# A change to a kernel

A Trainium2 kernel in raw Bass. Each change is traced through the code before it is run; then its result is given, and at the end why.

## The inputs

The reference program's inputs, by name, type and shape:

~~~text
x: float32 [1250, 1024]
src: int32 [20000]
dst: int32 [20000]
edge_type_8: int32 [20000]
L0_gnn_rms_w: float32 [1024]
L0_gnn_W_down: float32 [1024, 256]
L0_gnn_Wl: float32 [256, 256]
L0_gnn_Wr: float32 [256, 256]
L0_gnn_att: float32 [4, 64]
L0_gnn_W_up: float32 [256, 1024]
L1_gnn_W: float32 [1024, 1024]
L1_gnn_a: float32 [1, 2048]
L2_gnn_weight: float32 [8, 1024, 1024]
L2_gnn_root: float32 [1024, 1024]
L2_gnn_bias: float32 [1024]
L2_gnn_w_gate: float32 [2048, 1024]
L2_gnn_b_gate: float32 [1024]
L3_gnn_W: float32 [1024, 1024]
L3_gnn_b: float32 [1024]
~~~

## The kernel

This version passes the check below. Parts that the changes do not touch are left out, as marked.

~~~python
import concourse.bass as bass
from concourse import mybir
from contextlib import ExitStack
F32 = mybir.dt.float32
F32R = mybir.dt.float32r
F16 = mybir.dt.float16
I32 = mybir.dt.int32
ALU = mybir.AluOpType
ACT = mybir.ActivationFunctionType
AX = mybir.AxisListType
P = 128
N = 1250
D = 1024
E = 20000
NT = -(-N // P)
NP = NT * P
TAIL = N - (NT - 1) * P
KD = D // P
HALF = 512
R = 8
HID, H, DH = 256, 4, 64
HK = HID // P
EP = 125
EC = E // EP
G = 4
CH = EC // G
CE = G * P
# ... lines 28 to 31 left out
LN_EPS = 1e-5
class Phase(ExitStack):
    def __init__(self, nc):
        super().__init__()
        self.nc, self.sems = nc, []
        self.callback(self.clear)
    def sem(self, name):
        self.sems.append(self.nc.alloc_semaphore(name))
        return self.sems[-1]
    def clear(self):
        self.nc.clear_and_free_semaphores(self.sems)
        self.nc.all_engine_barrier()
class Count:
    def __init__(self, sem):
        self.sem, self.n = sem, 0
    def up(self, instruction, by=1):
        instruction.then_inc(self.sem, by)
        self.n += by
        return self.n
class LayerNormRelu:
    def __init__(self, ctx, nc, tag, ps, src_tiles=None):
        def sem(name):
            return ctx.sem(f"{tag}_{name}")
        def sb(name, shape, dt):
            return ctx.enter_context(nc.sbuf_tensor(f"{tag}_{name}", shape, dt))
        self.nc, self.ps = nc, ps
        self.h = sb("h", [P, 2, D], F32)
        self.hi = sb("hi", [P, 2, KD, P], F32R)
        self.lo = sb("lo", [P, 2, KD, P], F32R)
        self.h_ready = sem("h_ready")
# ... lines 62 to 68 left out
        for half in range(2):
# ... lines 70 to 75 left out
    def part_hi(self, act, b):
        for half in range(2):
            act.wait_ge(self.turned, 2 * b + half + 1)
            if b >= 2 and half == 0:
                act.wait_ge(self.used, b - 1)
            self.nc.scalar.activation(self.hi[:, b % 2, 4 * half:4 * half + 4, :].rearrange("p k n -> p (k n)"),
                                      self.ps[2 * (b % 2) + half][:, :], ACT.Copy).then_inc(self.hi_ready, 1)
    def part_lo(self, dve, b):
        for half in range(2):
            dve.wait_ge(self.hi_ready, 2 * b + half + 1)
            self.nc.vector.tensor_tensor(self.lo[:, b % 2, 4 * half:4 * half + 4, :].rearrange("p k n -> p (k n)"),
# ... lines 87 to 97 stand in the diff
                    last = self.nc.tensor.matmul(bank[:, 0:n], a[:, b % 2, k, :], w[:, k, c:c + n],
# ... lines 99 to 140 stand in the diff
            return ctx.sem(f"{tag}_{name}")
        self.nc, self.dram, self.width = nc, dram, width
        self.stage = ctx.enter_context(nc.sbuf_tensor(f"{tag}_stage", [P, 2, width], F32))
        self.hi = ctx.enter_context(nc.sbuf_tensor(f"{tag}_hi", [P, KD, width], F32R))
        self.lo = ctx.enter_context(nc.sbuf_tensor(f"{tag}_lo", [P, KD, width], F32R))
        self.loaded = [sem("loaded0"), sem("loaded1")]
        self.hi_out = sem("hi_out")
        self.lo_out = sem("lo_out")
    def load(self, sp):
        for k in range(KD):
            if k >= 2:
                sp.wait_ge(self.lo_out, k - 1)
            sp.dma_start(self.stage[:, k % 2, :], self.dram[k * P:(k + 1) * P, :]).then_inc(self.loaded[k % 2], 16)
    def part_hi(self, act, k):
        act.wait_ge(self.loaded[k % 2], 16 * (k // 2 + 1))
        self.nc.scalar.activation(self.hi[:, k, :], self.stage[:, k % 2, :], ACT.Copy).then_inc(self.hi_out, 1)
    def part_lo(self, dve, k):
        dve.wait_ge(self.hi_out, k + 1)
        self.nc.vector.tensor_tensor(self.lo[:, k, :], self.stage[:, k % 2, :], self.hi[:, k, :].bitcast(F32),
# ... lines 160 to 166 stand in the diff
        def sem(name):
# ... lines 168 to 174 stand in the diff
        wlr_hi, wlr_lo = sb("wlr_hi", [P, HK, 2 * HID], F32R), sb("wlr_lo", [P, HK, 2 * HID], F32R)
        att = sb("att", [P, HID])
        zero = sb("zero", [P, 6400])
        sumsq, meansq, rroot, rrms = sb("sumsq", [P, NT]), sb("meansq", [P, NT]), sb("rroot", [P, NT]), sb("rrms", [P, NT])
        sq = sb("sq", [P, D])
# ... lines 180 to 195 left out
        mult = [sb(f"mult{q}", [P, G]) for q in range(2)]
# ... lines 197 to 206 left out
        s_x = [sem(f"x_in{i}") for i in range(NT)]
        s_w, s_edges, s_rms = sem("w_in"), sem("edges_in"), sem("rms_in")
        s_xtail = sem("x_tail_zero")
        s_zero, s_cleared = sem("zero_ready"), [sem("pairs_cleared"), sem("typed_cleared")]
# ... lines 211 to 221 left out
        s_free, s_landed, s_begun = sem("gathered_read"), sem("puts_landed"), sem("gather_begun")
# ... lines 223 to 228 stand in the diff
            for b in range(NT):
                rows = P if b < NT - 1 else TAIL
                if b == NT - 1:
                    sp.wait_ge(s_xtail, 1)
                sp.dma_start(X[0:rows, b, :], a["x"][b * P:b * P + rows, :]).then_inc(s_x[b], 16)
            with nc.allow_non_contiguous_dma(reason="1024 scales, one per partition and tile"):
                sp.dma_start(rms[:, :], a["L0_gnn_rms_w"].rearrange("(k p) -> p k", p=P)).then_inc(s_rms, 16)
            wd.load(sp)
            for j, w in enumerate(("L0_gnn_Wl", "L0_gnn_Wr")):
                sp.dma_start(wlr[:, :, j * HID:(j + 1) * HID], a[w].rearrange("(k p) n -> p k n", p=P)).then_inc(s_w, 16)
            sp.dma_start(att[:, :], row_broadcast(a["L0_gnn_att"].rearrange("h d -> (h d)"), HID)).then_inc(s_w, 16)
            for b in range(NT):
# ... lines 241 to 246 stand in the diff
            nc.gpsimd.iota(slot_i[:, :], pattern=[[P, G]], base=0, channel_multiplier=1).then_inc(s_iota, 1)
            pool.wait_ge(s_cleared[0], 16 * (NP * NP * PAY // (P * 6400) + 1))
            pool.wait_ge(s_selfidx, 1)
            for b in range(NT):
                pool.wait_ge(s_self, b + 1)
                pool.indirect_dma_start(out=pairs[:, :], out_offset=bass.IndirectOffsetOnAxis(ap=self_idx[:, b:b + 1], axis=0),
                                        in_=self_pay[:, b, :], in_offset=None, compute_op=ALU.add).then_inc(s_put, 16)
# ... lines 254 to 257 left out
            def gather(i, u):
# ... lines 259 to 261 left out
                for j in range(G):
                    pool.indirect_dma_start(out=gl[u][:, j, :], out_offset=None, in_=xl_dram[:, :],
                                            in_offset=bass.IndirectOffsetOnAxis(ap=idx_s[u][:, j:j + 1], axis=0)).then_inc(s_gl[u], 16)
                    pool.indirect_dma_start(out=gr[u][:, j, :], out_offset=None, in_=xr_dram[:, :],
                                            in_offset=bass.IndirectOffsetOnAxis(ap=idx_d[u][:, j:j + 1], axis=0)).then_inc(s_gr[u], 16)
# ... lines 267 to 282 left out
            pool.wait_ge(s_put, CH * G * 16 + 16 * NT)
            pool.wait_ge(s_cleared[1], 16 * (R * NP * NP // (P * 6400) + 1))
        @block.scalar
        def _(act):
            for name, tile in (("src", src), ("dst", dst), ("edge_type_8", typ)):
                act.wait_ge(s_xtail, 2)
# ... lines 289 to 307 stand in the diff
                    act.wait_ge(ln.h_ready, b + 1)
                    nc.scalar.activation(sq[:, :], ln.h[:, b % 2, :], ACT.Square, accum_out=sumsq[:, b:b + 1]).then_inc(s_ss, 1)
                    ln.part_hi(act, b)
                    act.wait_ge(s_ms, b + 1)
                    nc.scalar.activation(rroot[:, b:b + 1], meansq[:, b:b + 1], ACT.Sqrt).then_inc(s_rr, 1)
                if b >= 1:
# ... lines 314 to 318 left out
                    nc.scalar.activation(xd[:, c % 2, :], ps[4][:, 0:HID], ACT.Copy, scale=rrms[:, c:c + 1]).then_inc(s_xd, 1)
# ... lines 320 to 338 left out
        def _(dve):
            chain = Count(s_chain)
            def link(ins):
                chain.up(ins)
                dve.wait_ge(s_chain, chain.n)
# ... lines 344 to 346 left out
                last = nc.vector.memset(tile[:, :], 0)
# ... lines 348 to 353 stand in the diff
                nc.vector.tensor_scalar(wd.stage[:, k % 2, :], wd.stage[:, k % 2, :], rms[:, k:k + 1], None, ALU.mult).then_inc(s_rms_done, 1)
# ... lines 355 to 361 stand in the diff
            nc.vector.tensor_copy(self_idx[:, :], node_f[:, :]).then_inc(s_selfidx, 1)
            link(nc.vector.tensor_copy(slot[:, :], slot_i[:, :]))
            link(nc.vector.tensor_scalar(live[:, :], slot[:, 0:1], float(EP), None, ALU.is_lt))
            link(nc.vector.tensor_scalar(spill[0][:, :], slot[:, :], float(NP * NP), None, ALU.add))
            link(nc.vector.tensor_scalar(spill[1][:, :], slot[:, :], float(R * NP * NP), None, ALU.add))
# ... lines 367 to 454 left out
        def _(pe):
# ... lines 456 to 480 left out
            with pe.Fori(0, CH) as i:
# ... lines 482 to 488 left out
                for q in range(2):
                    pe.wait_ge(s_eq, 2 * i + q + 3)
                    for j in range(G):
                        for g in range(G):
                            nc.tensor.matmul(ps[2 + q][:, j:j + 1], eq[q][:, g, j * P:(j + 1) * P],
# ... lines 494 to 500 stand in the diff
        def sem(name):
            return ctx.sem("p_" + name)
# ... lines 503 to 512 left out
        wu, wu_hi, wu_lo = sb("wu", [P, HK, D]), sb("wu_hi", [P, HK, D], F32R), sb("wu_lo", [P, HK, D], F32R)
        s_row = [sem("row_in0"), sem("row_in1")]
        s_w, s_whi, s_wlo = sem("wu_in"), sem("wu_hi_out"), sem("wu_lo_out")
        s_cnt, s_cntout = sem("cnt_ready"), [sem("cnt_out0"), sem("cnt_out1")]
        s_row_free = sem("row_read")
        s_chain, s_top, s_neg, s_exp, s_pc = sem("v_chain"), sem("top_ready"), sem("neg_ready"), sem("exp_ready"), sem("pc_ready")
# ... lines 519 to 525 stand in the diff
        CUTS = [(0, 4), (4, 4), (8, 2)]
        @block.sync
        def _(sp):
            sp.dma_start(wu[:, :, :], a["L0_gnn_W_up"].rearrange("(k p) n -> p k n", p=P)).then_inc(s_w, 16)
# ... lines 530 to 536 left out
            sp.wait_ge(s_cnt, NT)
# ... lines 538 to 553 stand in the diff
            def link(ins):
                chain.up(ins)
                dve.wait_ge(s_chain, chain.n)
            def up_add(b):
                dve.wait_ge(s_up, b + 1)
# ... lines 559 to 564 stand in the diff
                link(nc.vector.tensor_scalar_add(den[:, :].unsqueeze(2), sums[:, :, DH:DH + 1], 1e-16))
                link(nc.vector.reciprocal(iden[:, :], den[:, :]))
                nc.vector.tensor_tensor(agg[:, :].rearrange("p (h d) -> p h d", d=DH), sums[:, :, 0:DH],
                                        iden[:, :].unsqueeze(2).to_broadcast([P, H, DH]), ALU.mult).then_inc(s_norm, 1)
# ... lines 569 to 637 left out
        def _(pe):
# ... lines 639 to 671 left out
            for n in range(NT * H):
                turn_p(n)
                if n >= 1:
                    weigh(n - 1)
                    if n % H == 1 and n > H:
# ... lines 677 to 686 stand in the diff
        block = ctx.enter_context(nc.Block())
        @block.sync
        def _(sp):
            w.load(sp)
            f.sync(sp)
        @block.gpsimd
        def _(pool):
# ... lines 694 to 720 stand in the diff
            f.vector_end(dve)
# ... lines 722 to 734 stand in the diff
        self.make(ctx)
# ... lines 736 to 745 left out
    def scalar(self, act, b):
        pass
    def vector(self, dve, b):
# ... lines 749 to 755 stand in the diff
            def sem(name):
                return ctx.sem("a_" + name)
            self.vec = ctx.enter_context(nc.sbuf_tensor("a_vec", [P, 2 * D], F32))
            self.prod = ctx.enter_context(nc.sbuf_tensor("a_prod", [P, D], F32))
            self.vec_in, self.chain = sem("vec_in"), sem("v_chain")
        def sync(self, sp):
            sp.dma_start(self.vec[:, :], row_broadcast(a_row, 2 * D)).then_inc(self.vec_in, 16)
        def scalar(self, act, b):
            act.wait_ge(self.ln.used, b + 1)
            for n in range(2):
                last = nc.scalar.activation(h1[:, b, n * HALF:(n + 1) * HALF], self.bank(b, n)[:, :], ACT.Copy)
            last.then_inc(self.done, 1)
        def vector(self, dve, b):
            if b == 0:
                dve.wait_ge(self.vec_in, 16)
            dve.wait_ge(self.done, b + 1)
            for j, out in enumerate((al, ar)):
                if 2 * b + j > 0:
                    dve.wait_ge(self.chain, 2 * b + j)
                nc.vector.tensor_tensor_reduce(out=self.prod[:, :], in0=h1[:, b, :], in1=self.vec[:, j * D:(j + 1) * D], scale=1.0, scalar=0.0,
# ... lines 776 to 783 stand in the diff
        def sem(name):
            return ctx.sem("q_" + name)
# ... lines 786 to 792 left out
        neg, pos, en = sb("neg", [P, 2, D]), sb("pos", [P, 2, D]), sb("en", [P, 2, D])
        s_p = [sem(f"p_in{u}") for u in range(2)]
        s_deg, s_root, s_dinv = sem("deg_done"), sem("deg_root"), sem("dinv_ready")
# ... lines 796 to 802 stand in the diff
            for k in range(NT):
                sp.dma_start(p[:, k, :], t["counts"][k * P:(k + 1) * P, :]).then_inc(s_p[k // 5], 16)
            for b in range(NT):
# ... lines 806 to 811 stand in the diff
# ... lines 812 to 815 left out
            nc.scalar.activation(root[:, :], ps[3][:, 0:NT], ACT.Sqrt).then_inc(s_root, 1)
            for k in range(NT):
# ... lines 818 to 820 left out
                nc.scalar.activation(ex[:, k % 2, :], u2[:, k % 2, :], ACT.Exp, scale=-1.0).then_inc(s_ex, 1)
# ... lines 822 to 827 left out
        def _(dve):
            chain = Count(s_chain)
            def link(ins):
                chain.up(ins)
                dve.wait_ge(s_chain, chain.n)
# ... lines 833 to 846 left out
            def start(b):
# ... lines 848 to 855 left out
                for n in range(2):
                    last = nc.vector.tensor_scalar(pos[:, b % 2, n * HALF:(n + 1) * HALF], ps[2 * (b % 2) + n][:, :], irs[:, b:b + 1], 0.0, ALU.mult, ALU.max)
                last.then_inc(s_bank, 1)
            def end(b):
                dve.wait_ge(s_bank, b + 1)
# ... lines 861 to 866 stand in the diff
# ... lines 867 to 869 left out
        def _(pe):
# ... lines 871 to 881 left out
            for b in range(NT):
                if b >= 2:
                    pe.wait_ge(s_bank, b - 1)
                for k in range(NT):
# ... lines 886 to 888 left out
                    for n in range(2):
# ... lines 890 to 896 stand in the diff
                return ctx.sem("g_" + name)
            self.bias = ctx.enter_context(nc.sbuf_tensor("g_bias", [P, D], F32))
            self.z = ctx.enter_context(nc.sbuf_tensor("g_z", [P, 2, D], F32))
            self.bias_in, self.h_out, self.z_out = sem("bias_in"), [sem("h_out0"), sem("h_out1")], [sem("z_out0"), sem("z_out1")]
            self.h_hi, self.h_lo = sem("h16_hi"), sem("h16_lo")
        def sync(self, sp):
            sp.dma_start(self.bias[:, :], row_broadcast(a["L2_gnn_b_gate"], D)).then_inc(self.bias_in, 16)
            for b in range(NT + 1):
                if b < NT:
                    sp.wait_ge(self.ln.h_ready, b + 1)
                    sp.dma_start(t["h2"][b * P:(b + 1) * P, :], self.ln.h[:, b % 2, :]).then_inc(self.h_out[b % 2], 16)
                if b >= 1:
                    sp.wait_ge(self.done, b)
# ... lines 910 to 913 left out
        def gpsimd(self, pool):
            for b in range(NT):
                pool.wait_ge(self.ln.h_ready, b + 1)
                nc.gpsimd.tensor_copy(h16[:, 0, b, :], self.ln.h[:, b % 2, :]).then_inc(self.h_hi, 1)
                pool.wait_ge(self.h_hi, b + 1)
                nc.gpsimd.tensor_tensor(h16[:, 1, b, :], self.ln.h[:, b % 2, :], h16[:, 0, b, :], ALU.subtract).then_inc(self.h_lo, 1)
# ... lines 920 to 923 left out
        def vector(self, dve, b):
            if b == 0:
                dve.wait_ge(self.bias_in, 16)
            if b >= 2:
                dve.wait_ge(self.z_out[b % 2], 16 * (b // 2))
            dve.wait_ge(self.ln.used, b + 1)
# ... lines 930 to 937 stand in the diff
            self.bias_in = ctx.sem("o_bias_in")
        def sync(self, sp):
            sp.dma_start(self.bias[:, :], row_broadcast(a["L2_gnn_bias"], D)).then_inc(self.bias_in, 16)
        def vector(self, dve, b):
            if b == 0:
                dve.wait_ge(self.bias_in, 16)
            dve.wait_ge(self.ln.used, b + 1)
            for n in range(2):
                last = nc.vector.tensor_tensor(X[:, b, n * HALF:(n + 1) * HALF], self.bank(b, n)[:, :], self.bias[:, n * HALF:(n + 1) * HALF], ALU.add)
# ... lines 947 to 953 stand in the diff
            return ctx.enter_context(nc.sbuf_tensor("r_" + name, shape, dt))
        def sem(name):
            return ctx.sem("r_" + name)
# ... lines 957 to 962 left out
        w_hi, w_lo = sb("w_hi", [P, KD, D], F32R), sb("w_lo", [P, KD, D], F32R)
# ... lines 964 to 974 left out
        weight = a["L2_gnn_weight"]
        block = ctx.enter_context(nc.Block())
        @block.gpsimd
        def _(pool):
            def load(r, c, n, u, wait=True):
                c0, cw = DCH[c]
                if wait:
                    pool.wait_ge(s_cread, n - 1)
                    nc.gpsimd.sem_inc(s_begun, 1)
                src = table[bass.ds(r, 1)] if not isinstance(r, int) else table[r:r + 1]
                pool.dma_start(c16[u][:, :, 0:cw], src.rearrange("r p k n -> (r p) k n")[:, :, c0:c0 + cw]).then_inc(c_in[u], 16)
# ... lines 986 to 991 left out
        def _(sp):
            def load(r, k, wait=True):
                if wait:
                    sp.wait_ge(s_wlo, r * KD + (k - 1))
                w = weight[bass.ds(r, 1)] if not isinstance(r, int) else weight[r:r + 1]
                sp.dma_start(stage[:, k % 2, :], w.rearrange("r (k p) n -> k (r p) n", p=P)[k]).then_inc(w_in[k % 2], 16)
            for k in range(KD):
                load(0, k, k >= 2)
            with sp.Fori(1, R) as r:
                for k in range(KD):
                    load(r, k)
# ... lines 1003 to 1054 left out
        def _(pe):
# ... lines 1056 to 1094 left out
            def half(r, par):
# ... lines 1096 to 1101 left out
            body(1, 1, False)
# ... lines 1103 to 1109 stand in the diff
        def sem(name):
            return ctx.sem("z_" + name)
        w = Weights(ctx, nc, "zw", a["L2_gnn_w_gate"][0:D, :])
        hi, lo = sb("hi", [P, 2, KD, P], F32R), sb("lo", [P, 2, KD, P], F32R)
        th = sb("th", [P, 2, D])
        ins = {n: sb(n, [P, 2, D]) for n in ("zx", "h2", "x2")}
        arrived = [sem("in0"), sem("in1")]
        s_turn, s_hi, s_lo, s_mm, s_th, s_z, s_x, s_out = (sem(n) for n in (
            "turned", "hi_out", "lo_out", "product_done", "tanh_ready", "z_ready", "x_ready", "x_out"))
        s_chain = sem("v_chain")
        block = ctx.enter_context(nc.Block())
        @block.sync
        def _(sp):
            w.load(sp)
            for b in range(NT):
                if b >= 2:
                    sp.wait_ge(s_x, b - 1)
                for n in ins:
                    sp.dma_start(ins[n][:, b % 2, :], t[n][b * P:(b + 1) * P, :]).then_inc(arrived[b % 2], 16)
            for b in range(NT):
                sp.wait_ge(s_x, b + 1)
                sp.dma_start(t["x3"][b * P:(b + 1) * P, :], X[:, b, :]).then_inc(s_out, 16)
# ... lines 1132 to 1141 stand in the diff
                    nc.scalar.activation(hi[:, b % 2, 4 * n:4 * n + 4, :].rearrange("p k n -> p (k n)"), ps[2 * (b % 2) + n][:, :], ACT.Copy).then_inc(s_hi, 1)
                if b >= 2:
                    act.wait_ge(s_x, b - 1)
                nc.scalar.activation(th[:, b % 2, :], X[:, b, :], ACT.Tanh).then_inc(s_th, 1)
        @block.vector
        def _(dve):
            chain = Count(s_chain)
            def link(ins_):
                chain.up(ins_)
                dve.wait_ge(s_chain, chain.n)
            def lows(b):
                for n in range(2):
# ... lines 1154 to 1164 stand in the diff
                    zx, h2, x2 = (ins[n][:, u, :] for n in ("zx", "h2", "x2"))
                    dve.wait_ge(arrived[u], 48 * (c // 2 + 1))
                    dve.wait_ge(s_mm, c + 1)
                    for n in range(2):
                        cut = slice(n * HALF, (n + 1) * HALF)
                        last = nc.vector.tensor_tensor(zx[:, cut], ps[4 + 2 * u + n][:, :], zx[:, cut], ALU.add)
                    chain.up(last)
# ... lines 1172 to 1174 left out
                    link(nc.vector.tensor_tensor(th[:, u, :], th[:, u, :], h2, ALU.subtract))
# ... lines 1176 to 1181 stand in the diff
                for n in range(2):
                    if b >= 2:
                        pe.wait_ge(s_lo, 2 * (b - 2) + n + 1)
                    for k in range(4):
# ... lines 1186 to 1212 stand in the diff
        s_in, s_bias = [sem("w_in0"), sem("w_in1")], sem("bias_in")
        s_turn, s_hi, s_lo, s_done, s_chain = sem("w_turned"), sem("w_hi_out"), sem("w_lo_out"), sem("read"), sem("v_chain")
        block = ctx.enter_context(nc.Block())
        @block.sync
        def _(sp):
            for o in range(KD):
                if o >= 2:
                    sp.wait_ge(s_turn, 2 * (o - 1))
                sp.dma_start(stage[:, o % 2, :], a["L3_gnn_W"][o * P:(o + 1) * P, :]).then_inc(s_in[o % 2], 16)
# ... lines 1222 to 1228 stand in the diff
                nc.scalar.activation(w_hi[:, 4 * n:4 * n + 4, o * P:(o + 1) * P], ps[4 + g % 4][:, :].rearrange("p (k n) -> p k n", n=P), ACT.Copy).then_inc(s_hi, 1)
            for b in range(NT):
                act_h(nc, act, ln, X, st, b)
# ... lines 1232 to 1238 stand in the diff
                nc.vector.tensor_tensor(w_lo[:, 4 * n:4 * n + 4, o * P:(o + 1) * P], ps[4 + g % 4][:, :].rearrange("p (k n) -> p k n", n=P),
                                        w_hi[:, 4 * n:4 * n + 4, o * P:(o + 1) * P].bitcast(F32), ALU.subtract).then_inc(s_lo, 1)
# ... lines 1241 to 1272 left out
def spread_phase(nc, a, t, cst, X, ps, dinv, out):
    with Phase(nc) as ctx:
        def sb(name, shape, dt=F32):
            return ctx.enter_context(nc.sbuf_tensor("f_" + name, shape, dt))
        def sem(name):
            return ctx.sem("f_" + name)
# ... lines 1279 to 1283 left out
        s_x, s_mm, s_add, s_out = [sem("x_in0"), sem("x_in1")], sem("sums_done"), sem("x_added"), sem("out")
        block = ctx.enter_context(nc.Block())
        @block.gpsimd
        def _(pool):
            for k in range(NT):
                pool.dma_start(c[:, k, :], t["counts"][k * P:(k + 1) * P, :]).then_inc(s_c[k], 16)
        @block.scalar
        def _(act):
            for k in range(NT):
                nc.scalar.activation(y_hi[:, k, :], X[:, k, :], ACT.Copy).then_inc(s_hi, 1)
# ... lines 1294 to 1335 left out
        block = ctx.enter_context(nc.Block())
# ... lines 1337 to 1347 left out
        def _(dve):
            nc.vector.memset(cst["weigh"][:, 0:1], 1.0)
            nc.vector.memset(cst["weigh"][:, 1:2], 1.0 + LATER)
            nc.vector.memset(cst["weigh"][:, 2:3], LATER)
            nc.vector.memset(cst["ones"][:, :], 1.0)
            nc.vector.memset(cst["ones16"][:, :], 1.0)
def gnn_kernel(nc, a, out, stop=None):
    t = {"xl": nc.dram_tensor("t_xl", [NP, HID], F32, kind="Internal").ap(),
         "xr": nc.dram_tensor("t_xr", [NP, HID], F32, kind="Internal").ap(),
         "pairs": nc.dram_tensor("t_pairs", [NP * NP + CE, PAY], F32, kind="Internal").ap(),
         "typed": nc.dram_tensor("t_typed", [R * NP * NP + CE, 1], F32, kind="Internal").ap(),
         "counts": nc.dram_tensor("t_counts", [NP, NP], F32, kind="Internal").ap()}
    for n in ("x2", "x3", "h2", "zx"):
        t[n] = nc.dram_tensor("t_" + n, [NP, D], F32, kind="Internal").ap()
    with Phase(nc) as ctx:
        def sb(name, shape, dt=F32):
            return ctx.enter_context(nc.sbuf_tensor(name, shape, dt))
        ps = [ctx.enter_context(nc.psum_tensor(f"bank{i}", [P, HALF], F32)) for i in range(8)]
        cst = {"ident": sb("ident", [P, P]), "tri": sb("tri", [P, P], F16), "weigh": sb("weigh", [P, 4], F16),
               "ones": sb("ones", [P, 2]), "ones16": sb("ones16", [P, 2], F16)}
# ... lines 1368 to 1391 stand in the diff
def kernel(**inputs):
# ... lines 1393 to 1406 left out
~~~

## The check

Each version is built for the chip and then run in the instruction-level simulator with its race detector on. The run must end, and the outputs must be finite and agree with the reference within bounds. A version can fail by a data race, a semaphore race, a deadlock, NaN or inf, wrong values, a read of memory that it has not written, or a refusal by the build. The simulator fills memory that was never written with NaN and refuses most reads of bytes that still belong to an earlier tile.

## Change 1, to the kernel above

~~~diff
--- before.py
+++ after.py
@@ -87,11 +87,13 @@
                                          self.ps[2 * (b % 2) + half][:, :],
                                          self.hi[:, b % 2, 4 * half:4 * half + 4, :].rearrange("p k n -> p (k n)").bitcast(F32),
                                          ALU.subtract).then_inc(self.lo_ready, 1)
-    def product(self, pe, b, w_hi, w_lo, banks, width=D):
+    def product(self, pe, b, w_hi, w_lo, banks, width=D, w_ready=None):
         cuts = [(c, min(HALF, width - c)) for c in range(0, width, HALF)]
         for k in range(KD):
             if k % 4 == 0:
                 pe.wait_ge(self.lo_ready, 2 * b + k // 4 + 1)
+            if w_ready is not None and b == 0:
+                pe.wait_ge(w_ready, k + 1)
             for a, w, first, end in ((self.hi, w_hi, k == 0, False), (self.hi, w_lo, False, False),
                                      (self.lo, w_hi, False, k == KD - 1)):
                 for bank, (c, n) in zip(banks, cuts):
@@ -99,42 +101,35 @@
                                                  start=first, stop=end)
         last.then_inc(self.used, 1)
         return last
-def norm_stats(nc, ctx, tag):
-    def sb(name, shape, dt=F32):
-        return ctx.enter_context(nc.sbuf_tensor(f"{tag}_{name}", shape, dt))
-    s = {"parts": sb("parts", [P, NT, 2, 6]), "mv": sb("mv", [P, NT, 2]), "var": sb("var", [P, NT]),
-         "std": sb("std", [P, NT]), "rstd": sb("rstd", [P, NT]), "shift": sb("shift", [P, NT])}
-    for name in ("stat", "std_ready", "norm_ready"):
-        s["s_" + name] = ctx.sem(f"{tag}_{name}")
-    return s
-def dve_stats(nc, dve, X, s, wait_tile=None):
-    stat = Count(s["s_stat"])
-    for b in range(NT):
-        if wait_tile is not None:
-            wait_tile(b)
-        for half in range(2):
-            stat.up(nc.vector.bn_stats(s["parts"][:, b, half, :], X[:, b, half * HALF:(half + 1) * HALF]))
-    for b in range(NT):
-        dve.wait_ge(stat.sem, 2 * b + 2)
-        nc.vector.bn_aggr(s["mv"][:, b, :], s["parts"][:, b, :, :].rearrange("p a c -> p (a c)")).then_inc(stat.sem, 1)
-        stat.n += 1
-    dve.wait_ge(stat.sem, stat.n)
-    stat.up(nc.vector.tensor_scalar_add(s["var"][:, :], s["mv"][:, :, 1], LN_EPS))
-    dve.wait_ge(s["s_std_ready"], 1)
-    stat.up(nc.vector.reciprocal(s["rstd"][:, :], s["std"][:, :]))
-    dve.wait_ge(stat.sem, stat.n)
-    nc.vector.scalar_tensor_tensor(out=s["shift"][:, :], in0=s["mv"][:, :, 0], scalar=-1.0, in1=s["rstd"][:, :],
-                                   op0=ALU.mult, op1=ALU.mult).then_inc(s["s_norm_ready"], 1)
-STATS = 3 * NT + 1
-def act_std(nc, act, s):
-    act.wait_ge(s["s_stat"], STATS)
-    nc.scalar.activation(s["std"][:, :], s["var"][:, :], ACT.Sqrt).then_inc(s["s_std_ready"], 1)
-    act.wait_ge(s["s_norm_ready"], 1)
+class Norm:
+    def __init__(self, nc, sb):
+        self.nc = nc
+        self.parts, self.mv = sb("parts", [P, NT, 2, 6]), sb("mv", [P, NT, 2])
+        self.var, self.std = sb("var", [P, NT]), sb("std", [P, NT])
+        self.rstd, self.shift = sb("rstd", [P, NT]), sb("shift", [P, NT])
+    def begin(self, ctx, tag):
+        self.s_var, self.s_std = ctx.sem(tag + "_var"), ctx.sem(tag + "_std")
+        self.s_rstd, self.s_ready = ctx.sem(tag + "_rstd"), ctx.sem(tag + "_norm_ready")
+    def tile(self, X, b, link):
+        self.nc.vector.bn_stats(self.parts[:, b, 0, :], X[:, b, 0:HALF])
+        link(self.nc.vector.bn_stats(self.parts[:, b, 1, :], X[:, b, HALF:D]))
+        link(self.nc.vector.bn_aggr(self.mv[:, b, :], self.parts[:, b, :, :].rearrange("p a c -> p (a c)")))
+    def vector(self, dve):
+        self.nc.vector.tensor_scalar_add(self.var[:, :], self.mv[:, :, 1], LN_EPS).then_inc(self.s_var, 1)
+        dve.wait_ge(self.s_std, 1)
+        self.nc.vector.reciprocal(self.rstd[:, :], self.std[:, :]).then_inc(self.s_rstd, 1)
+        dve.wait_ge(self.s_rstd, 1)
+        self.nc.vector.scalar_tensor_tensor(out=self.shift[:, :], in0=self.mv[:, :, 0], scalar=-1.0, in1=self.rstd[:, :],
+                                            op0=ALU.mult, op1=ALU.mult).then_inc(self.s_ready, 1)
+    def scalar(self, act):
+        act.wait_ge(self.s_var, 1)
+        self.nc.scalar.activation(self.std[:, :], self.var[:, :], ACT.Sqrt).then_inc(self.s_std, 1)
+        act.wait_ge(self.s_ready, 1)
 def act_h(nc, act, ln, X, s, b):
     if b >= 2:
         act.wait_ge(ln.turned, 2 * (b - 2) + 2)
-    nc.scalar.activation(ln.h[:, b % 2, :], X[:, b, :], ACT.Relu, bias=s["shift"][:, b:b + 1],
-                         scale=s["rstd"][:, b:b + 1]).then_inc(ln.h_ready, 1)
+    nc.scalar.activation(ln.h[:, b % 2, :], X[:, b, :], ACT.Relu, bias=s.shift[:, b:b + 1],
+                         scale=s.rstd[:, b:b + 1]).then_inc(ln.h_ready, 1)
 class Weights:
     def __init__(self, ctx, nc, tag, dram, width=D):
         def sem(name):
@@ -160,7 +155,7 @@
                                      ALU.subtract).then_inc(self.lo_out, 1)
 def row_broadcast(dram_row, width):
     return dram_row.rearrange("(a n) -> a n", a=1).to_broadcast([P, width])
-def edge_phase(nc, a, t, cst, X, ps, keep):
+def edge_phase(nc, a, t, cst, X, ps, keep, st):
     with Phase(nc) as ctx:
         def sb(name, shape, dt=F32):
             return ctx.enter_context(nc.sbuf_tensor("e_" + name, shape, dt))
@@ -168,7 +163,7 @@
             return ctx.sem("e_" + name)
         ident, tri, ones_w = cst["ident"], cst["tri"], cst["weigh"]
         ln = LayerNormRelu(ctx, nc, "n0", ps)
-        st = norm_stats(nc, ctx, "s0")
+        st.begin(ctx, "s0")
         wd = Weights(ctx, nc, "wd", a["L0_gnn_W_down"], HID)
         rms = sb("rms", [P, KD])
         wlr = sb("wlr", [P, HK, 2 * HID])
@@ -223,6 +218,14 @@
         xl_dram, xr_dram, pairs, typed = t["xl"], t["xr"], t["pairs"], t["typed"]
         keep_xl, mult8, idx8 = keep["xl"], keep["mult8"], keep["idx8"]
         n_zero = [(pairs, NP * NP * PAY), (typed, R * NP * NP)]
+        def clear(eng, q):
+            tab, size = n_zero[q]
+            w = tab.shape[1]
+            flat = tab[0:size // w, :].rearrange("a b -> (a b)").rearrange("(c p n) -> c p n", p=P, n=6400)
+            for c in range(flat.shape[0]):
+                eng.dma_start(flat[c], zero[:, :]).then_inc(s_cleared[q], 16)
+            eng.dma_start(tab[size // w:size // w + CE, :].rearrange("(p n) w -> p (n w)", p=P),
+                          zero[:, 0:CE * w // P]).then_inc(s_cleared[q], 16)
         block = ctx.enter_context(nc.Block())
         @block.sync
         def _(sp):
@@ -241,6 +244,7 @@
                 sp.wait_ge(s_xl, b + 1)
                 sp.dma_start(xl_dram[b * P:(b + 1) * P, :], xlr[:, b % 2, 0:HID]).then_inc(s_tab[b % 2], 16)
                 sp.dma_start(xr_dram[b * P:(b + 1) * P, :], xlr[:, b % 2, HID:2 * HID]).then_inc(s_tab[b % 2], 16)
+            clear(sp, 1)
         @block.gpsimd
         def _(pool):
             nc.gpsimd.iota(node_i[:, :], pattern=[[P, NT]], base=0, channel_multiplier=1).then_inc(s_iota, 1)
@@ -289,19 +293,15 @@
                 act.dma_start(tile[0:EP, 0:EC], a[name].rearrange("(p c) -> p c", c=EC)).then_inc(s_edges, 16)
             act.wait_ge(s_zero, 1)
             act.wait_ge(s_x[NT - 1], 16)
-            for (tab, size), s_zeroed in zip(n_zero, s_cleared):
-                tail = tab[size // tab.shape[1]:size // tab.shape[1] + CE, :].rearrange("(p n) w -> p (n w)", p=P)
-                act.dma_start(tail, zero[:, 0:CE * tab.shape[1] // P]).then_inc(s_zeroed, 16)
-                flat = tab[0:size // tab.shape[1], :].rearrange("a b -> (a b)").rearrange("(c p n) -> c p n", p=P, n=6400)
-                for c in range(flat.shape[0]):
-                    act.dma_start(flat[c], zero[:, :]).then_inc(s_zeroed, 16)
+            act.wait_ge(s_w, 48)
+            clear(act, 0)
             act.wait_ge(s_rms, 16)
             for k in range(KD):
                 act.wait_ge(s_rms_done, k + 1)
                 nc.scalar.activation(wd.hi[:, k, :], wd.stage[:, k % 2, :], ACT.Copy).then_inc(wd.hi_out, 1)
             act.wait_ge(s_w, 48)
             nc.scalar.activation(wlr_hi[:, :, :], wlr[:, :, :], ACT.Copy).then_inc(s_wl_hi, 1)
-            act_std(nc, act, st)
+            st.scalar(act)
             for b in range(NT + 1):
                 if b < NT:
                     act_h(nc, act, ln, X, st, b)
@@ -348,6 +348,9 @@
             link(last)
             nc.vector.sem_inc(s_xtail, 1)
             nc.vector.memset(zero[:, :], 0.0).then_inc(s_zero, 1)
+            for b in range(NT):
+                dve.wait_ge(s_x[b], 16)
+                st.tile(X, b, link)
             dve.wait_ge(s_rms, 16)
             for k in range(KD):
                 dve.wait_ge(wd.loaded[k % 2], 16 * (k // 2 + 1))
@@ -355,7 +358,7 @@
                 wd.part_lo(dve, k)
             dve.wait_ge(s_wl_hi, 1)
             nc.vector.tensor_tensor(wlr_lo[:, :, :], wlr[:, :, :], wlr_hi[:, :, :].bitcast(F32), ALU.subtract).then_inc(s_wl_lo, 1)
-            dve_stats(nc, dve, X, st, lambda b: dve.wait_ge(s_x[b], 16))
+            st.vector(dve)
             dve.wait_ge(s_iota, 2)
             link(nc.vector.tensor_copy(node_f[:, :], node_i[:, :]))
             link(nc.vector.tensor_scalar(node_f[:, :], node_f[:, :], float(NP + 1), None, ALU.mult))
@@ -494,7 +497,7 @@
                                              ones_w[:, (1 if g < j else 0):(2 if g < j else 1)], start=(g == 0), stop=False)
                         last = nc.tensor.matmul(ps[2 + q][:, j:j + 1], eqd[q][:, j, :], ones_w[:, 2:3], start=False, stop=True)
                     last.then_inc(s_mult, 1)
-def pair_phase(nc, a, t, cst, X, ps, keep):
+def pair_phase(nc, a, t, cst, X, ps, keep, st):
     with Phase(nc) as ctx:
         def sb(name, shape, dt=F32):
             return ctx.enter_context(nc.sbuf_tensor("p_" + name, shape, dt))
@@ -519,7 +522,6 @@
         s_turn, s_pT, s_head = sem("p_turned"), sem("pT_ready"), sem("head_done")
         s_norm, s_aggT, s_ahi, s_alo, s_up, s_xadd = (sem(n) for n in (
             "agg_normed", "agg_turned", "agg_hi_out", "agg_lo_out", "up_done", "x_added"))
-        s_typed = sem("typed_put")
         rows_dram, counts, typed = t["pairs"], t["counts"], t["typed"]
         keep_xl, mult8, idx8 = keep["xl"], keep["mult8"], keep["idx8"]
         block = ctx.enter_context(nc.Block())
@@ -538,16 +540,6 @@
             sp.dma_start(counts[(NT - 1) * P:NT * P, :], cnt[(NT - 1) % 2][:, :]).then_inc(s_cntout[(NT - 1) % 2], 16)
             for u in range(2):
                 sp.wait_ge(s_cntout[u], 16 * (NT // 2))
-        @block.gpsimd
-        def _(pool):
-            for c in range(CH):
-                if c >= 1:
-                    pool.wait_ge(s_typed, 16 * G * c)
-                for j in range(G):
-                    e = c * G + j
-                    pool.indirect_dma_start(out=typed[:, :], out_offset=bass.IndirectOffsetOnAxis(ap=idx8[:, e:e + 1], axis=0),
-                                            in_=mult8[:, e:e + 1], in_offset=None, compute_op=ALU.add).then_inc(s_typed, 16)
-            pool.wait_ge(s_typed, 16 * G * CH)
         @block.vector
         def _(dve):
             chain = Count(s_chain)
@@ -559,6 +551,8 @@
                 for n in range(2):
                     last = nc.vector.tensor_tensor(X[:, b, n * HALF:(n + 1) * HALF], X[:, b, n * HALF:(n + 1) * HALF], ps[6 + n][:, :], ALU.add)
                 last.then_inc(s_xadd, 1)
+                dve.wait_ge(s_xadd, b + 1)
+                st.tile(X, b, link)
             def finish(b):
                 dve.wait_ge(s_head, H * (b + 1))
                 sums = ps[4][:, 0:H * (DH + 2)].rearrange("p (h d) -> p h d", d=DH + 2)
@@ -677,10 +671,11 @@
                         turn_up(n // H - 1)
             weigh(NT * H - 1)
             turn_up(NT - 1)
-def product_phase(nc, a, t, cst, X, ps, tag, weight, finish):
+def product_phase(nc, a, t, cst, X, ps, st, tag, weight, finish, new_norm=True):
     with Phase(nc) as ctx:
         ln = LayerNormRelu(ctx, nc, tag, ps)
-        st = norm_stats(nc, ctx, tag + "s")
+        if new_norm:
+            st.begin(ctx, tag + "s")
         w = Weights(ctx, nc, tag + "w", weight)
         done = ctx.sem(tag + "_read")
         f = finish(ctx, ln, done)
@@ -694,27 +689,32 @@
             f.gpsimd(pool)
         @block.scalar
         def _(act):
-            w.part_hi(act, 0)
-            w.part_hi(act, 1)
-            act_std(nc, act, st)
-            for k in range(2, KD):
-                w.part_hi(act, k)
+            if new_norm:
+                st.scalar(act)
             for b in range(NT + 1):
                 if b < NT:
                     f.before_h(act, b)
                     act_h(nc, act, ln, X, st, b)
-                    ln.part_hi(act, b)
+                    if b == 0:
+                        for k in range(KD):
+                            w.part_hi(act, k)
+                            if k == 1:
+                                ln.part_hi(act, b)
+                    else:
+                        ln.part_hi(act, b)
                 if b >= 1:
                     f.scalar(act, b - 1)
         @block.vector
         def _(dve):
-            w.part_lo(dve, 0)
-            w.part_lo(dve, 1)
-            dve_stats(nc, dve, X, st)
-            for k in range(2, KD):
-                w.part_lo(dve, k)
+            if new_norm:
+                st.vector(dve)
             for b in range(NT + 1):
-                if b < NT:
+                if b == 0:
+                    for k in range(KD):
+                        w.part_lo(dve, k)
+                        if k == 1:
+                            ln.part_lo(dve, b)
+                elif b < NT:
                     ln.part_lo(dve, b)
                 if b >= 1:
                     f.vector(dve, b - 1)
@@ -722,13 +722,12 @@
         @block.tensor
         def _(pe):
             ln.turn(pe, cst["ident"][:, :], 0)
-            pe.wait_ge(w.lo_out, KD)
             for b in range(NT):
                 if b + 1 < NT:
                     ln.turn(pe, cst["ident"][:, :], b + 1)
                 if b >= 2:
                     pe.wait_ge(done, b - 1)
-                ln.product(pe, b, w.hi, w.lo, [ps[4 + 2 * (b % 2)], ps[5 + 2 * (b % 2)]])
+                ln.product(pe, b, w.hi, w.lo, [ps[4 + 2 * (b % 2)], ps[5 + 2 * (b % 2)]], w_ready=w.lo_out)
 class Finish:
     def __init__(self, nc, ctx, ln, done, ps, X):
         self.nc, self.ln, self.done, self.ps, self.X = nc, ln, done, ps, X
@@ -749,7 +748,7 @@
         pass
     def vector_end(self, dve):
         pass
-def attention_phase(nc, a, t, cst, X, ps, h1, al, ar):
+def attention_phase(nc, a, t, cst, X, ps, st, h1, al, ar):
     a_row = a["L1_gnn_a"].rearrange("a n -> (a n)")
     class F(Finish):
         def make(self, ctx):
@@ -776,8 +775,8 @@
                                                op0=ALU.mult, op1=ALU.add, accum_out=out[:, b:b + 1]).then_inc(self.chain, 1)
         def vector_end(self, dve):
             dve.wait_ge(self.chain, 2 * NT)
-    product_phase(nc, a, t, cst, X, ps, "a1", a["L1_gnn_W"], lambda ctx, ln, done: F(nc, ctx, ln, done, ps, X))
-def neighbour_phase(nc, a, t, cst, X, ps, h1, al, ar, dinv):
+    product_phase(nc, a, t, cst, X, ps, st, "a1", a["L1_gnn_W"], lambda ctx, ln, done: F(nc, ctx, ln, done, ps, X))
+def neighbour_phase(nc, a, t, cst, X, ps, st, h1, al, ar, dinv, keep):
     with Phase(nc) as ctx:
         def sb(name, shape, dt=F32):
             return ctx.enter_context(nc.sbuf_tensor("q_" + name, shape, dt))
@@ -796,7 +795,7 @@
         s_row, s_rowout = sem("al_turned"), sem("al_row_out")
         s_chain, s_u, s_ex, s_pr = sem("v_chain"), sem("u_ready"), sem("ex_ready"), sem("p_ready")
         s_agg, s_neg, s_en, s_x, s_out = sem("agg_done"), sem("neg_ready"), sem("exp_ready"), sem("x_ready"), sem("x_out")
-        s_bank = sem("banks_read")
+        s_bank, s_typed = sem("banks_read"), sem("typed_put")
         block = ctx.enter_context(nc.Block())
         @block.sync
         def _(sp):
@@ -806,6 +805,16 @@
                 sp.wait_ge(s_x, b + 1)
                 sp.dma_start(t["x2"][b * P:(b + 1) * P, :], X[:, b, :]).then_inc(s_out, 16)
             sp.wait_ge(s_out, 16 * NT)
+        @block.gpsimd
+        def _(pool):
+            for c in range(CH):
+                if c >= 1:
+                    pool.wait_ge(s_typed, 16 * G * c)
+                for j in range(G):
+                    e = c * G + j
+                    pool.indirect_dma_start(out=t["typed"][:, :], out_offset=bass.IndirectOffsetOnAxis(ap=keep["idx8"][:, e:e + 1], axis=0),
+                                            in_=keep["mult8"][:, e:e + 1], in_offset=None, compute_op=ALU.add).then_inc(s_typed, 16)
+            pool.wait_ge(s_typed, 16 * G * CH)
         @block.scalar
         def _(act):
             for c in range(3):
@@ -861,6 +870,8 @@
                 link(nc.vector.tensor_tensor(X[:, b, :], X[:, b, :], pos[:, b % 2, :], ALU.add))
                 dve.wait_ge(s_en, b + 1)
                 nc.vector.scalar_tensor_tensor(out=X[:, b, :], in0=en[:, b % 2, :], scalar=-1.0, in1=X[:, b, :], op0=ALU.add, op1=ALU.add).then_inc(s_x, 1)
+                dve.wait_ge(s_x, b + 1)
+                st.tile(X, b, link)
             for b in range(NT):
                 start(b)
                 if b >= 1:
@@ -890,7 +901,7 @@
                         nc.tensor.matmul(ps[2 * (b % 2) + n][:, :], p[:, k, b * P:(b + 1) * P], h1[:, k, n * HALF:(n + 1) * HALF], start=first, stop=end)
                     last = nc.tensor.matmul(ps[6 + b % 2][:, 0:1], p[:, k, b * P:(b + 1) * P], ones[:, 0:1], start=first, stop=end)
                 last.then_inc(s_agg, 1)
-def gate_x_phase(nc, a, t, cst, X, ps, h16):
+def gate_x_phase(nc, a, t, cst, X, ps, st, h16):
     class F(Finish):
         def make(self, ctx):
             def sem(name):
@@ -930,8 +941,8 @@
             for n in range(2):
                 last = nc.vector.tensor_tensor(self.z[:, b % 2, n * HALF:(n + 1) * HALF], self.bank(b, n)[:, :], self.bias[:, n * HALF:(n + 1) * HALF], ALU.add)
             last.then_inc(self.done, 1)
-    product_phase(nc, a, t, cst, X, ps, "g2", a["L2_gnn_w_gate"][D:2 * D, :], lambda ctx, ln, done: F(nc, ctx, ln, done, ps, X))
-def root_phase(nc, a, t, cst, X, ps):
+    product_phase(nc, a, t, cst, X, ps, st, "g2", a["L2_gnn_w_gate"][D:2 * D, :], lambda ctx, ln, done: F(nc, ctx, ln, done, ps, X))
+def root_phase(nc, a, t, cst, X, ps, st):
     class F(Finish):
         def make(self, ctx):
             self.bias = ctx.enter_context(nc.sbuf_tensor("o_bias", [P, D], F32))
@@ -947,7 +958,7 @@
             last.then_inc(self.done, 1)
         def vector_end(self, dve):
             dve.wait_ge(self.done, NT)
-    product_phase(nc, a, t, cst, X, ps, "o2", a["L2_gnn_root"], lambda ctx, ln, done: F(nc, ctx, ln, done, ps, X))
+    product_phase(nc, a, t, cst, X, ps, st, "o2", a["L2_gnn_root"], lambda ctx, ln, done: F(nc, ctx, ln, done, ps, X), new_norm=False)
 def relation_phase(nc, a, t, cst, X, ps, h16):
     with Phase(nc) as ctx:
         def sb(name, shape, dt=F32):
@@ -1103,7 +1114,7 @@
             with pe.Fori(1, R // 2) as i:
                 body(2 * i, 0, False)
                 body(2 * i + 1, 1, False)
-def gate_phase(nc, a, t, cst, X, ps):
+def gate_phase(nc, a, t, cst, X, ps, st):
     with Phase(nc) as ctx:
         def sb(name, shape, dt=F32):
             return ctx.enter_context(nc.sbuf_tensor("z_" + name, shape, dt))
@@ -1132,10 +1143,13 @@
             sp.wait_ge(s_out, 16 * NT)
         @block.scalar
         def _(act):
-            for k in range(KD):
-                w.part_hi(act, k)
-            for b in range(NT):
+            for b in range(NT):
+                if b == 1:
+                    for k in range(2, KD):
+                        w.part_hi(act, k)
                 for n in range(2):
+                    if b == 0:
+                        w.part_hi(act, n)
                     act.wait_ge(s_turn, 2 * b + n + 1)
                     if b >= 2 and n == 0:
                         act.wait_ge(s_mm, b - 1)
@@ -1154,11 +1168,15 @@
                     dve.wait_ge(s_hi, 2 * b + n + 1)
                     nc.vector.tensor_tensor(lo[:, b % 2, 4 * n:4 * n + 4, :].rearrange("p k n -> p (k n)"), ps[2 * (b % 2) + n][:, :],
                                             hi[:, b % 2, 4 * n:4 * n + 4, :].rearrange("p k n -> p (k n)").bitcast(F32), ALU.subtract).then_inc(s_lo, 1)
-            for k in range(KD):
-                w.part_lo(dve, k)
             for b in range(NT + 1):
+                if b == 0:
+                    w.part_lo(dve, 0)
+                    w.part_lo(dve, 1)
                 if b < NT:
                     lows(b)
+                if b == 0:
+                    for k in range(2, KD):
+                        w.part_lo(dve, k)
                 if b >= 1:
                     c = b - 1
                     u = c % 2
@@ -1176,6 +1194,8 @@
                     link(nc.vector.tensor_tensor(th[:, u, :], th[:, u, :], zx, ALU.mult))
                     link(nc.vector.tensor_tensor(x2, x2, h2, ALU.add))
                     nc.vector.tensor_tensor(X[:, c, :], x2, th[:, u, :], ALU.add).then_inc(s_x, 1)
+                    dve.wait_ge(s_x, b)
+                    st.tile(X, c, link)
         @block.tensor
         def _(pe):
             def turn(b):
@@ -1186,27 +1206,28 @@
                         last = nc.tensor.transpose(ps[2 * (b % 2) + n][:, k * P:(k + 1) * P], X[:, b, (4 * n + k) * P:(4 * n + k + 1) * P], cst["ident"][:, :])
                     last.then_inc(s_turn, 1)
             turn(0)
-            pe.wait_ge(w.lo_out, KD)
             for b in range(NT):
                 if b + 1 < NT:
                     turn(b + 1)
                 if b >= 2:
                     pe.wait_ge(s_z, b - 1)
                 for k in range(KD):
+                    if b == 0:
+                        pe.wait_ge(w.lo_out, k + 1)
                     if k % 4 == 0:
                         pe.wait_ge(s_lo, 2 * b + k // 4 + 1)
                     for x_, w_, f, e in ((hi, w.hi, k == 0, False), (hi, w.lo, False, False), (lo, w.hi, False, k == KD - 1)):
                         for n in range(2):
                             last = nc.tensor.matmul(ps[4 + 2 * (b % 2) + n][:, :], x_[:, b % 2, k, :], w_[:, k, n * HALF:(n + 1) * HALF], start=f, stop=e)
                 last.then_inc(s_mm, 1)
-def linear_phase(nc, a, t, cst, X, ps, dinv):
+def linear_phase(nc, a, t, cst, X, ps, st, dinv):
     with Phase(nc) as ctx:
         def sb(name, shape, dt=F32):
             return ctx.enter_context(nc.sbuf_tensor("l_" + name, shape, dt))
         def sem(name):
             return ctx.sem("l_" + name)
         ln = LayerNormRelu(ctx, nc, "l3", ps)
-        st = norm_stats(nc, ctx, "l3s")
+        st.begin(ctx, "l3s")
         stage = sb("stage", [P, 2, D])
         w_hi, w_lo = sb("w_hi", [P, KD, D], F32R), sb("w_lo", [P, KD, D], F32R)
         bias = sb("bias", [P, D])
@@ -1222,7 +1243,7 @@
             sp.dma_start(bias[:, :], row_broadcast(a["L3_gnn_b"], D)).then_inc(s_bias, 16)
         @block.scalar
         def _(act):
-            act_std(nc, act, st)
+            st.scalar(act)
             for g in range(2 * KD):
                 o, n = g // 2, g % 2
                 act.wait_ge(s_turn, g + 1)
@@ -1232,7 +1253,7 @@
                 ln.part_hi(act, b)
         @block.vector
         def _(dve):
-            dve_stats(nc, dve, X, st)
+            st.vector(dve)
             for g in range(2 * KD):
                 o, n = g // 2, g % 2
                 dve.wait_ge(s_hi, g + 1)
@@ -1368,24 +1389,25 @@
         X = sb("x", [P, NT, D])
         al, ar, dinv = sb("al", [P, NT]), sb("ar", [P, NT]), sb("dinv", [P, NT])
         constants(nc, cst)
-        phases = 0
+        st = Norm(nc, sb)
+        keep = {"mult8": sb("mult8", [P, EC]), "idx8": sb("idx8", [P, EC], I32)}
         with ExitStack() as part:
             def keep_sb(name, shape, dt=F32):
                 return part.enter_context(nc.sbuf_tensor(name, shape, dt))
-            keep = {"xl": keep_sb("keep_xl", [P, NT, H, DH + 2]), "mult8": keep_sb("mult8", [P, EC]), "idx8": keep_sb("idx8", [P, EC], I32)}
-            edge_phase(nc, a, t, cst, X, ps, keep)
-            pair_phase(nc, a, t, cst, X, ps, keep)
+            keep["xl"] = keep_sb("keep_xl", [P, NT, H, DH + 2])
+            edge_phase(nc, a, t, cst, X, ps, keep, st)
+            pair_phase(nc, a, t, cst, X, ps, keep, st)
         with ExitStack() as part:
             h1 = part.enter_context(nc.sbuf_tensor("h1", [P, NT, D], F32))
-            attention_phase(nc, a, t, cst, X, ps, h1, al, ar)
-            neighbour_phase(nc, a, t, cst, X, ps, h1, al, ar, dinv)
+            attention_phase(nc, a, t, cst, X, ps, st, h1, al, ar)
+            neighbour_phase(nc, a, t, cst, X, ps, st, h1, al, ar, dinv, keep)
         with ExitStack() as part:
             h16 = part.enter_context(nc.sbuf_tensor("h16", [P, 2, NT, D], F16))
-            gate_x_phase(nc, a, t, cst, X, ps, h16)
-            root_phase(nc, a, t, cst, X, ps)
+            gate_x_phase(nc, a, t, cst, X, ps, st, h16)
+            root_phase(nc, a, t, cst, X, ps, st)
             relation_phase(nc, a, t, cst, X, ps, h16)
-        gate_phase(nc, a, t, cst, X, ps)
-        linear_phase(nc, a, t, cst, X, ps, dinv)
+        gate_phase(nc, a, t, cst, X, ps, st)
+        linear_phase(nc, a, t, cst, X, ps, st, dinv)
         spread_phase(nc, a, t, cst, X, ps, dinv, out)
 _INS = ["x", "src", "dst", "edge_type_8", "L0_gnn_rms_w", "L0_gnn_W_down", "L0_gnn_Wl", "L0_gnn_Wr", "L0_gnn_att", "L0_gnn_W_up",
         "L1_gnn_W", "L1_gnn_a", "L2_gnn_weight", "L2_gnn_root", "L2_gnn_bias", "L2_gnn_w_gate", "L2_gnn_b_gate", "L3_gnn_W", "L3_gnn_b"]
~~~

### Trace

**Step 1. Hunks in order.**
- `product`: gains `w_ready`, a wait at b == 0.
- `norm_stats`/`dve_stats`/`act_std` become class `Norm`, with buffers parts, mv, var, std, rstd, shift and semaphores `_var`, `_std`, `_rstd`, `_norm_ready`.
- `act_h`: reads `s.shift` and `s.rstd`.
- `edge_phase`: `st.begin`; new `clear(eng, q)` on `zero`, `pairs`, `typed`, `s_cleared`. SP calls `clear(sp, 1)` after the xl/xr stores. ACT gets `act.wait_ge(s_w, 48)` and `clear(act, 0)` before the wd loop. DVE runs `st.tile` before the rms work.
- `pair_phase`: typed scatter and `s_typed` removed; `st.tile` after each X add.
- `product_phase`: weight splits move around tile 0; `new_norm` flag.
- `neighbour_phase`: typed scatter arrives on the Pool queue; `st.tile` after each X.
- `gate_x_phase` and `root_phase`: pass `st`; root uses `new_norm=False`.
- `gate_phase`: weight split interleaved; `st.tile` on X[c].
- `linear_phase`: `st.begin`, `st.scalar`, `st.vector`.
- Top level: `st`, `mult8`, `idx8` move outside the `part` stacks.

**Step 2. Norm.tile.** The first `bn_stats` carries no increment; the second is linked, then `bn_aggr` is linked. Does `bn_aggr` wait for half 0? VectorE's queue is strict FIFO, as the Trainium skill's PSUM page says, and the linked wait is on the later instruction of the same engine, with the pipeline flushed between operations. Half 0 is therefore written before half 1's increment. The form matches the `last.then_inc` pairs used elsewhere on this engine. `vector` then reads `mv` after the last link, `reciprocal` waits on `s_std`, and `shift` waits on `s_rstd`. Each of these semaphores has a single increment per phase.

**Step 3. Edge phase, SP queue.** The printed order is: ten loads of X (the last waits `s_xtail` 1), the rms load, `wd.load(sp)`, two wlr loads with `s_w` +16 each, and the att load with `s_w` +16. So `s_w` reaches 48 only when all three DMAs after `wd.load` have landed.
By hand, `wd.load` does:
- k = 0: `loaded[0]` becomes 16, no wait.
- k = 1: `loaded[1]` becomes 16, no wait.
- k = 2: `sp.wait_ge(self.lo_out, k - 1)`, that is `lo_out` >= 1.
- k = 7: `lo_out` >= 6.

SP cannot pass k = 2, and cannot reach the first `s_w` DMA, until `lo_out` is 1, and finally 6.

**Step 4. Who raises `lo_out`?** DVE, in `wd.part_lo(dve, k)`. Its queue: memsets, `s_xtail`, `s_zero`, then `st.tile` for b = 0..9 waiting `s_x[b]` 16. Those X loads precede `wd.load` on SP, so the new loop is not stuck. Next come `s_rms` 16, `wd.loaded[0]` 16, and the scale by rms with `s_rms_done` 1. Then `part_lo(0)` waits `dve.wait_ge(self.hi_out, k + 1)`, that is `hi_out` >= 1.

**Step 5. Who raises `hi_out`?** ACT, in `nc.scalar.activation(wd.hi[:, k, :], ...).then_inc(wd.hi_out, 1)`. ACT's queue after the change is: edge loads, `s_zero` 1, `s_x[NT - 1]` 16, `act.wait_ge(s_w, 48)`, `clear(act, 0)`, `s_rms` 16, then the wd loop. The first `hi_out` increment stands behind `s_w` >= 48.
The cycle is:
- ACT holds at `s_w` 48, value 0.
- SP holds at `lo_out` 1, value 0, in front of every `s_w` DMA.
- DVE holds at `hi_out` 1, value 0.

Could another queue raise `s_w`? The shown increments add up to exactly 3 × 16 = 48, the same total that the old wait after the wd loop used. Those DMAs are all behind `wd.load` on SP. Before the change, the `s_w` wait came after all eight `hi_out` increments, so SP could finish `wd.load`. Nothing printed breaks the cycle now, on any schedule.

**Step 6. `clear` itself.** For q = 0 there are NP·NP·PAY/819200 chunks plus one tail, 16 each, matching `pool.wait_ge(s_cleared[0], ...+ 1)`. For q = 1, 8·1280·1280/819200 = 16 chunks plus a tail give 17 × 16, equal to `16 * (R * NP * NP // (P * 6400) + 1)`. On SP, `clear(sp, 1)` reads `zero`; is `s_zero` ordered before it? SP waited `s_xl`, whose producers follow ACT work that waited on `s_zero` and later DVE results, so the memset is ordered. This closes.

**Step 7. Moved typed scatter.** `mult8` and `idx8` are now allocated outside `part`, written in the edge phase, and read in `neighbour_phase`. They live until the end. The edge phase's last Pool wait on `s_cleared[1]` puts the zeroing before it. The phase barrier and `pool.wait_ge(s_typed, 16 * G * CH)` precede `relation_phase`, the later place for a typed reader. In the pair phase no shown line uses `s_typed` any more.

**Step 8. product_phase.** ACT at b = 0: `act_h`, w hi 0, w hi 1, `ln.part_hi(0)`, w hi 2..7. DVE: w lo 0, 1, `ln.part_lo(0)`, w lo 2..7. SP needs `lo_out` >= k − 1, and DVE supplies it in that order. PE turns tile 0 and then tile 1. Tile 1 needs h of tile 1, which ACT makes after w hi 7. That needs `lo_out` from DVE, which needs no PE work beyond turn 0. No cycle. `w_ready` k + 1 precedes each k. With `new_norm=False`, root reads rstd/shift made in gate_x, whose printed finish writes z, not X.

**Step 9. gate_phase.** ACT: w hi 0, hi half 0, w hi 1, hi half 1, then w hi 2..7 at b = 1. DVE: w lo 0, 1, lows(0), w lo 2..7. Lows(0) needs `s_hi` 2, which ACT gives before w hi 2. This is consistent. `dve.wait_ge(s_x, b)` with c = b − 1 is exactly the increment of X[c].

**Step 10. Space.** `Norm` takes 480 + 80 + 4·40 = 720 bytes per partition, and mult8 with idx8 takes 1280. Growth is about 2 KiB. Totals cannot be formed, since several buffers are left out.

**Step 11. Weighing.** The certain fault is the three-way wait in the first large phase: ACT on `s_w` 48, SP on `lo_out` 1, DVE on `hi_out` 1. It is met before any later phase, and it depends on no timing. A build refusal over space is only a small unproved possibility. The forecast is that the version will hang in the edge phase.

Verdict before the run: it deadlocks (chance of passing: 2 in 100).

### Result

The version deadlocked.

~~~text
DeadlockException: Deadlock detected!
simulate(): machine quiescent with 17 timeline(s) still parked — deadlock:
  core 0 I-111: parked on SemWait { wait: SyncWait { sync_type: semaphore, id: 113, ant_name: Some("wd_lo_out"), wait_mode: sem_ge_imm, wait_value: Some(1), wait_reg: None }, receive_overhead_ns: 0 }
  core 0 I-1395: parked on SemWait { wait: SyncWait { sync_type: semaphore, id: 113, ant_name: Some("wd_lo_out"), wait_mode: sem_ge_imm, wait_value: Some(8), wait_reg: None }, receive_overhead_ns: 12 }
  core 0 I-178: parked on SemWait { wait: SyncWait { sync_type: semaphore, id: 129, ant_name: Some("e_pairs_cleared"), wait_mode: sem_ge_imm, wait_value: Some(176), wait_reg: None }, receive_overhead_ns: 8 }
  core 0 I-434: parked on SemWait { wait: SyncWait { sync_type: semaphore, id: 124, ant_name: Some("e_w_in"), wait_mode: sem_ge_imm, wait_value: Some(48), wait_reg: None }, receive_overhead_ns: 4 }
  core 0 I-778: parked on SemWait { wait: SyncWait { sync_type: semaphore, id: 112, ant_name: Some("wd_hi_out"), wait_mode: sem_ge_imm, wait_value: Some(1), wait_reg: None }, receive_overhead_ns: 7 }
[cut]
~~~

## Trying a fix

Step 5 found it: `e_w_in` 48 is ACT's new early wait, `wd_lo_out` 1 SP's, `wd_hi_out` 1 DVE's; Pool's `e_pairs_cleared` 176 follows. The message is cut. `clear(act, 0)` belongs behind the later, reachable `s_w` wait, which keeps the deferral.

~~~diff
--- before.py
+++ after.py
@@ -294,6 +294,4 @@
             act.wait_ge(s_zero, 1)
             act.wait_ge(s_x[NT - 1], 16)
-            act.wait_ge(s_w, 48)
-            clear(act, 0)
             act.wait_ge(s_rms, 16)
             for k in range(KD):
@@ -301,4 +299,5 @@
                 nc.scalar.activation(wd.hi[:, k, :], wd.stage[:, k % 2, :], ACT.Copy).then_inc(wd.hi_out, 1)
             act.wait_ge(s_w, 48)
+            clear(act, 0)
             nc.scalar.activation(wlr_hi[:, :, :], wlr[:, :, :], ACT.Copy).then_inc(s_wl_hi, 1)
             st.scalar(act)
~~~

ACT now reaches the `wd` loop without `s_w`, so `hi_out`, `lo_out` and the weight loads can advance to 48; the clears then give Pool its 176. No printed wait before them needs Pool. `s_zero` still precedes them, and the counts are unchanged. The build has already accepted the space. The remaining risk is a race in the later phases, or a count in left-out lines that the extra links of `st.tile` upset. Chance of passing: 84 in 100.

The patched version passed the check.

The pass confirms that ACT can reach the `wd` loop and that the check finds no second fault behind the wait; the patched version was not run on a chip. The patch cures the fault. `clear(act, 0)` still follows `s_w` 48, but it is now issued after ACT's part of the `wd` loop, not before it as change 1 had it. The order of DMAs on SP, `wd.load(sp)` first, was another place to mend.

## Why change 1 failed

Each queue runs its waits in program order, so a wait must not stand on its queue ahead of an instruction on which the increments it needs depend. Before the change, ACT's only printed `s_w` wait came after the whole `wd` loop, which let SP finish `wd.load`. A chip would hang too: the Trainium skill's page "Debugging Trainium Hangs" names unsatisfiable semaphore waits as a cause of hangs.

The trace in hindsight. The forecast before the first run was right, and steps 3 to 5 decided it.

Step 2 has one false ground: "with the pipeline flushed between operations" is used to order half 0's write. The Trainium skill's page "VectorE: DVE Perf Modes" says that the DRAIN is not a data-visibility fence. Among what it measured as removing the stale read are a semaphore and one intervening DVE op. Here DVE waits for the increment of the linked half-1 `bn_stats`, a later instruction of the same engine than half 0's, so the order still holds.

Step 10 left the space open. The message came from `simulate()`, after the build, so space was no longer open once the version had run. The patched version keeps the rest of the change, and its pass settles the doubts closed in steps 6 to 9 for the simulator only.

To carry over. When a wait is moved or added earlier on one engine's queue, find where its increments are issued, and check whether any wait ahead of them on that queue needs, directly or through other queues, the waiting engine's later instructions.
